# A change to a kernel

A Trainium2 kernel in Tile for eight cores. Each change is traced through the code before it is run; then its result is given, and at the end why.

## The inputs

From the reference program:

~~~python
kernel_name = 'mk_adaln_d1_jaxref_r8_2bd802'
~~~

The reference program's inputs, by name, type and shape, before any split over the cores:

~~~text
L0_attn_x: bfloat16 [8, 512, 128]
L0_attn_Wqkv: bfloat16 [384, 128]
L0_attn_bqkv: bfloat16 [384]
L0_attn_Wout: bfloat16 [128, 128]
L0_attn_bout: bfloat16 [128]
L0_attn_gamma: bfloat16 [128]
L0_attn_beta: bfloat16 [128]
L0_ffn_ln1_w: bfloat16 [128]
L0_ffn_ln1_b: bfloat16 [128]
L0_ffn_w_qkv: bfloat16 [128, 384]
L0_ffn_w_proj: bfloat16 [128, 128]
L0_ffn_ln2_w: bfloat16 [128]
L0_ffn_ln2_b: bfloat16 [128]
L0_ffn_gate_w: bfloat16 [128, 8]
L0_ffn_gate_b: bfloat16 [8]
L0_ffn_w1: bfloat16 [8, 128, 512]
L0_ffn_w2: bfloat16 [8, 512, 128]
L0_c: bfloat16 [8, 128]
L0_wmod: bfloat16 [128, 768]
~~~

## The kernel

This version passes the check below.

~~~python
import numpy as np
import concourse.bass as bass
import concourse.tile as tile
from concourse import mybir
F32 = mybir.dt.float32
BF = mybir.dt.bfloat16
FH = mybir.dt.float16
U32 = mybir.dt.uint32
A = mybir.AluOpType
AF = mybir.ActivationFunctionType
PSUM = bass.MemoryType.PSUM
P = 128
NT = 4
H = 16
HE = 8
NE = 8
ROWS_A = ["bq", "bk", "bv", "bout", "gamma", "beta"]
ROWS_B = ["ln2w", "ln2b", "gate_b"]
RI = {n: i for rows in (ROWS_A, ROWS_B) for i, n in enumerate(rows)}
NR = len(ROWS_A)
SHIFT = 72.0
def input_shard_spec():
    ax = ("core_a", "core_b", "hbm")
    return {"L0_attn_x": (ax, None, None), "L0_c": (ax, None)}
def _consts():
    ident = np.eye(P, dtype=np.float32)
    causal = np.triu(np.ones((64, 64), np.float32))
    causal = np.concatenate([causal, causal], axis=0)
    m16 = (np.arange(P)[:, None] // HE == np.arange(H)[None, :]).astype(np.float32)
    hm = np.repeat(m16.reshape(P, 4, 4).sum(1), P, axis=1)
    bd = np.repeat(m16, HE + 1, axis=1)
    code = np.concatenate([ident * (e + 1) - 1 for e in range(NE)], axis=1)
    iota8 = np.tile(np.arange(NE, dtype=np.float32), (P, 1))
    sel = np.zeros((NR, NR, P), np.float32)
    for r in range(NR):
        sel[r, r] = 1
    f = lambda *t: np.concatenate(t, axis=1).astype(np.float16)
    return f(ident), f(sel.reshape(NR, -1)), f(causal, hm, bd), f(iota8, code)
def kernel(tc, ins, outs):
    nc = tc.nc
    out = outs[0]
    I = {k[3:]: v for k, v in ins.items()}
    x, c = I["attn_x"], I["c"]
    tabs = [nc.inline_tensor(t, name=n) for t, n in zip(_consts(), ("t_id", "t_sel", "t_mask", "t_code"))]
    from contextlib import ExitStack
    with ExitStack() as st:
        cp = st.enter_context(tc.tile_pool(name="cp", bufs=1))
        wk = st.enter_context(tc.tile_pool(name="wk", bufs=3))
        sp = st.enter_context(tc.tile_pool(name="sp", bufs=2, space=PSUM))
        ap = st.enter_context(tc.tile_pool(name="ap", bufs=2, space=PSUM))
        mp = st.enter_context(tc.tile_pool(name="mp", bufs=2, space=PSUM))
        def load(shape, dt, name, src, eng=nc.sync):
            t = cp.tile(shape, dt, name=name)
            eng.dma_start(out=t[:], in_=src)
            return t
        def row(v, r=1):
            return v[:].rearrange("(r d) -> r d", r=r)
        def col(v):
            return v.rearrange("(p o) -> p o", o=1)
        veca = cp.tile([len(ROWS_A), P], BF, name="veca")
        vecb = cp.tile([len(ROWS_B), P], BF, name="vecb")
        nc.gpsimd.memset(vecb[:], 0.0)
        xt = load([P, NT, P], BF, "xt", x[0].rearrange("(t p) d -> p t d", p=P))
        ident_t = load([P, P], FH, "ident", tabs[0][:], nc.scalar)
        ccol = load([P, 1], BF, "ccol", col(c[0]), nc.scalar)
        wq_n = load([P, 3, P], BF, "wq_n", I["attn_Wqkv"].rearrange("(j p) d -> p j d", p=P))
        wmod = load([P, 6 * P], BF, "wmod", I["wmod"][:], nc.scalar)
        nc.sync.dma_start(out=veca[0:3, :], in_=row(I["attn_bqkv"], 3))
        sel_t = load([NR, NR * P], FH, "sel_t", tabs[1][:], nc.scalar)
        nc.sync.dma_start(out=veca[3:4, :], in_=row(I["attn_bout"]))
        nc.sync.dma_start(out=veca[4:5, :], in_=row(I["attn_gamma"]))
        nc.sync.dma_start(out=veca[5:6, :], in_=row(I["attn_beta"]))
        masks = load([P, P * 4 + 64 + 144], FH, "masks", tabs[2][:])
        wo_n = load([P, P], BF, "wo_n", I["attn_Wout"][:])
        lncol = cp.tile([P, 2], BF, name="lncol")
        nc.sync.dma_start(out=lncol[:, 0:1], in_=col(I["ffn_ln1_w"]))
        nc.sync.dma_start(out=lncol[:, 1:2], in_=col(I["ffn_ln1_b"]))
        w2qkv = load([P, 3 * P], BF, "w2qkv", I["ffn_w_qkv"][:])
        wproj = load([P, P], BF, "wproj", I["ffn_w_proj"][:])
        nc.sync.dma_start(out=vecb[0:1, :], in_=row(I["ffn_ln2_w"]))
        nc.sync.dma_start(out=vecb[1:2, :], in_=row(I["ffn_ln2_b"]))
        nc.sync.dma_start(out=vecb[2:3, 0:NE], in_=row(I["ffn_gate_b"]))
        gw = load([P, NE], BF, "gw", I["ffn_gate_w"][:])
        codes = load([P, NE + NE * P], FH, "codes", tabs[3][:])
        w1 = load([P, NE, 512], BF, "w1", I["ffn_w1"].rearrange("e d h -> d e h"))
        w2 = cp.tile([P, 4, NE, P], BF, name="w2")
        for cc in range(4):
            nc.sync.dma_start(out=w2[:, cc], in_=I["ffn_w2"][:, cc * P:(cc + 1) * P, :].rearrange("e p d -> p e d"))
        ident = ident_t[:]
        def sel(r, n=P):
            k = len(ROWS_A) if r in ROWS_A else len(ROWS_B)
            return sel_t[0:k, RI[r] * P:RI[r] * P + n]
        causal = masks[:, 0:64]
        hmd = masks[:, 64:64 + 512].rearrange("p (j t) -> p j t", j=4)
        bd = masks[:, 576:576 + 144]
        iota8 = codes[:, 0:NE]
        code = codes[:, NE:NE + NE * P]
        identb = cp.tile([P, P], BF, name="identb")
        nc.vector.tensor_copy(out=identb[:], in_=ident)
        nhalf = cp.tile([P, 4], F32, name="nhalf")
        nc.gpsimd.memset(nhalf[:], -0.5)
        def mtile(shape, dt=F32):
            return mp.tile(shape, dt, name="m")
        th = cp.tile([P, 1], F32, name="th")
        nc.scalar.activation(th[:], ccol[:], AF.Tanh, scale=0.5)
        sc = cp.tile([P, 1], FH, name="sc")
        nc.vector.scalar_tensor_tensor(out=sc[:], in0=th[:], scalar=1.0, in1=ccol[:], op0=A.add, op1=A.mult)
        wT_p = mtile([P, 3, P], BF)
        for j in range(3):
            nc.tensor.transpose(wT_p[:, j, :], wq_n[:, j, :], identb[:])
        wT = cp.tile([P, 3, P], BF, name="wT")
        nc.scalar.copy(wT[:], wT_p[:])
        modT = mtile([P, 2])
        for j in range(2):
            nc.tensor.matmul(modT[:, j:j + 1], wmod[:, j * P:(j + 1) * P], sc[:], start=(j == 0), stop=(j == 1))
        mods = cp.tile([P, 2], F32, name="mods")
        nc.vector.tensor_scalar(out=mods[:, 0:1], in0=modT[:, 0:1], scalar1=0.5, scalar2=None, op0=A.mult)
        nc.vector.tensor_scalar(out=mods[:, 1:2], in0=modT[:, 1:2], scalar1=0.5, scalar2=1.0, op0=A.mult, op1=A.add)
        scb = cp.tile([P, P], FH, name="scb")
        nc.gpsimd.tensor_copy(out=scb[:], in_=sc[:, 0:1].to_broadcast([P, P]))
        woT = cp.tile([P, P], BF, name="woT")
        mb = cp.tile([P, 4, P], F32, name="mb")
        gg = cp.tile([P, 2, P], F32, name="gg")
        sg = cp.tile([P, 2, P], F32, name="sg")
        gam = cp.tile([P, P], F32, name="gam")
        gbe = cp.tile([P, P], F32, name="gbe")
        cb1 = cp.tile([P, P], F32, name="cb1")
        xb = cp.tile([P, NT, P], F32, name="xb")
        vb = cp.tile([P, 2, P], F32, name="vb")
        def setup2():
            wo_p = mtile([P, P], BF)
            nc.tensor.transpose(wo_p[:], wo_n[:], identb[:])
            nc.scalar.copy(woT[:], wo_p[:])
            mb_p = mtile([P, 4, P])
            nc.tensor.matmul(mb_p[:], scb[:], wmod[:, 2 * P:6 * P], start=True, stop=True)
            nc.scalar.activation(mb[:], mb_p[:], AF.Copy, scale=0.5)
            gsrc = mb[:, 0:4:3, :]
            nc.gpsimd.tensor_scalar(out=sg[:], in0=gsrc, scalar1=0.0, scalar2=2.0, op0=A.is_ge, op1=A.mult)
            nc.gpsimd.tensor_scalar(out=sg[:], in0=sg[:], scalar1=-1.0, scalar2=1.0, op0=A.add, op1=A.mult)
            nc.gpsimd.tensor_tensor(out=gg[:], in0=sg[:], in1=gsrc, op=A.mult)
            nc.gpsimd.tensor_scalar(out=gg[:], in0=gg[:], scalar1=0.25, scalar2=None, op0=A.max)
            nc.gpsimd.tensor_tensor(out=gg[:], in0=sg[:], in1=gg[:], op=A.mult)
            va = wk.tile([P, 2, P], F32, name="va")
            va_p = mtile([P, 2, P])
            for k, r in enumerate(("gamma", "beta")):
                nc.tensor.matmul(va_p[:, k, :], sel(r), veca[:], start=(k == 0), stop=(k == 1))
            nc.scalar.copy(va[:], va_p[:])
            nc.gpsimd.tensor_tensor(out=gam[:], in0=gg[:, 0, :], in1=va[:, 0, :], op=A.mult)
            nc.gpsimd.tensor_tensor(out=gbe[:], in0=gg[:, 0, :], in1=va[:, 1, :], op=A.mult)
            for i in range(NT):
                nc.gpsimd.tensor_tensor(out=xb[:, i, :], in0=xt[:, i, :], in1=gbe[:], op=A.add)
            nc.gpsimd.tensor_scalar(out=cb1[:], in0=mb[:, 2, :], scalar1=1.0, scalar2=1.0, op0=A.add, op1=A.mult)
        def setup3():
            vb_p = mtile([P, 2, P])
            for k, r in enumerate(("ln2w", "ln2b")):
                nc.tensor.matmul(vb_p[:, k, :], sel(r), vecb[:], start=(k == 0), stop=(k == 1))
            nc.scalar.copy(vb[:], vb_p[:])
        def ln_stats(src, eps=1e-5):
            s6 = wk.tile([P, 6], F32, name="s6")
            nc.vector.bn_stats(out=s6[:], in_=src)
            mv = wk.tile([P, 2], F32, name="mv")
            nc.vector.bn_aggr(out=mv[:], in_=s6[:])
            ve = wk.tile([P, 1], F32, name="ve")
            nc.gpsimd.tensor_scalar(out=ve[:], in0=mv[:, 1:2], scalar1=eps, scalar2=None, op0=A.add)
            rs = wk.tile([P, 1], F32, name="rs")
            nc.gpsimd.tensor_tensor(out=rs[:], in0=ve[:], in1=nhalf[:, 0:1], op=A.pow)
            return mv[:, 0:1], rs[:]
        hT = cp.tile([P, NT, P], FH, name="hT")
        qk = cp.tile([P, NT, 2, P], FH, name="qk")
        vones = cp.tile([P, NT, H, 9], FH, name="vones")
        nc.gpsimd.memset(vones[:, :, :, 8:9], 1.0)
        v2 = cp.tile([P, NT, H, 9], FH, name="v2")
        nc.gpsimd.memset(v2[:, :, :, 8:9], 1.0)
        ktok = cp.tile([P, NT, P], FH, name="ktok")
        x1 = cp.tile([P, NT, P], F32, name="x1")
        h2 = cp.tile([P, NT, P], F32, name="h2")
        h2h = cp.tile([P, NT, P], FH, name="h2h")
        q2 = cp.tile([P, NT, P], FH, name="q2")
        k2m = cp.tile([P, NT, 4, P], FH, name="k2m")
        kr = cp.tile([P, 4], F32, name="kr")
        pt = cp.tile([P, NT, NT, H, P], BF, name="pt")
        fin = cp.tile([P, NT, P], BF, name="fin")
        def stage_a(i, mid=None):
            mu, rs = ln_stats(xt[:, i, :])
            xh = wk.tile([P, P], FH, name="xh")
            nc.vector.tensor_scalar(out=xh[:], in0=xt[:, i, :], scalar1=mu, scalar2=rs, op0=A.subtract, op1=A.mult)
            xT = mtile([P, P], FH)
            nc.tensor.transpose(xT[:], xh[:], ident)
            nc.vector.tensor_scalar(out=hT[:, i, :], in0=xT[:], scalar1=mods[:, 1:2], scalar2=mods[:, 0:1], op0=A.mult, op1=A.add)
            if mid:
                mid()
            qkp = mtile([P, 3, P])
            for j, r in enumerate(("bq", "bk")):
                nc.tensor.matmul(qkp[:, j, :], wT[:, j, :], hT[:, i, :], start=(j == 0), stop=False)
                nc.tensor.matmul(qkp[:, j, :], veca[:], sel(r), start=False, stop=False)
            nc.tensor.matmul(qkp[:, 2, :], hT[:, i, :], wT[:, 2, :], start=False, stop=False)
            nc.tensor.matmul(qkp[:, 2, :], sel("bv"), veca[:], start=False, stop=True)
            ee = wk.tile([P, 2, P], F32, name="ee")
            nc.scalar.activation(ee[:], qkp[:, 0:2, :], AF.Exp)
            rr = wk.tile([P, 2, P], F32, name="rr")
            nc.vector.tensor_scalar(out=rr[:], in0=qkp[:, 0:2, :], scalar1=0.0, scalar2=1e-4, op0=A.max, op1=A.add)
            nc.vector.scalar_tensor_tensor(out=qk[:, i], in0=ee[:], scalar=1.0, in1=rr[:], op0=A.min, op1=A.add)
            nc.scalar.copy(vones[:, i, :, 0:8], qkp[:, 2, :].rearrange("p (h f) -> p h f", h=H))
            km = wk.tile([P, 4, P], FH, name="km")
            nc.vector.tensor_tensor(out=km[:], in0=qk[:, i, 1, None, :].to_broadcast([P, 4, P]), in1=hmd, op=A.mult)
            kT = mtile([P, P], FH)
            nc.tensor.transpose(kT[:], qk[:, i, 1, :], ident)
            nc.scalar.copy(ktok[:, i, :], kT[:])
            am = wk.tile([P, 4, 4, 64], BF, name="am", bufs=2)
            for half in range(2):
                sps = sp.tile([P, 2, 8, 64], F32, name="s")
                for s in range(2):
                    for j in range(4):
                        for g2 in range(2):
                            g = 2 * half + g2
                            nc.tensor.matmul(sps[64 * s:64 * s + 64, g2, j, :], km[32 * g:32 * g + 32, j, 64 * s:64 * s + 64],
                                             qk[32 * g:32 * g + 32, i, 0, 64 * s:64 * s + 64], start=True, stop=True)
                nc.vector.tensor_tensor(out=am[:, 2 * half:2 * half + 2], in0=sps[:, :, 0:4, :],
                                        in1=causal[:, None, None, :].to_broadcast([P, 2, 4, 64]), op=A.mult)
            av = ap.tile([P, H, 9], F32, name="acc")
            ss = [1] if i == 0 else [0, 1]
            kv = mtile([P, 2, 144])
            for s in ss:
                for t in range(i):
                    nc.tensor.matmul(kv[:, s, :], ktok[:, t, :], vones[:, t].rearrange("p h f -> p (h f)"), start=(s == ss[0] and t == 0), stop=False)
                if s == 1:
                    nc.tensor.matmul(kv[:, 1, :], ktok[0:64, i, :], vones[0:64, i].rearrange("p h f -> p (h f)"), start=(i == 0), stop=True)
            kvs = wk.tile([P, 2, 144], BF, name="kvs")
            nc.vector.tensor_tensor(out=kvs[:, ss[0]:2, :], in0=kv[:, ss[0]:2, :], in1=bd[:, None, :].to_broadcast([P, len(ss), 144]), op=A.mult)
            for s in range(2):
                r = slice(64 * s, 64 * s + 64)
                if s in ss:
                    nc.tensor.matmul(av[r].rearrange("p h f -> p (h f)"), qk[:, i, 0, r], kvs[:, s, :], start=True, stop=False)
                for h in range(H):
                    nc.tensor.matmul(av[r, h, :], am[r, h // 4, h % 4, :], vones[r, i, h, :], start=(s not in ss and h == 0), stop=(h == H - 1))
            den = wk.tile([P, H], F32, name="den")
            nc.vector.tensor_scalar(out=den[:], in0=av[:, :, 8], scalar1=1e-4 * 8 ** 0.5, scalar2=None, op0=A.add)
            nc.vector.reciprocal(out=den[:], in_=den[:])
            ao = wk.tile([P, H, HE], FH, name="ao")
            nc.vector.tensor_tensor(out=ao[:], in0=av[:, :, 0:8], in1=den[:, :, None].to_broadcast([P, H, HE]), op=A.mult)
            aT_p = mtile([P, P], FH)
            nc.tensor.transpose(aT_p[:], ao[:].rearrange("p h f -> p (h f)"), ident)
            aT = wk.tile([P, P], FH, name="aT")
            nc.vector.tensor_copy(out=aT[:], in_=aT_p[:])
            op = mtile([P, P])
            nc.tensor.matmul(op[:], aT[:], woT[:], start=True, stop=False)
            nc.tensor.matmul(op[:], sel("bout"), veca[:], start=False, stop=True)
            mu, rs = ln_stats(op[:])
            t1 = wk.tile([P, P], F32, name="t1")
            nc.vector.scalar_tensor_tensor(out=t1[:], in0=op[:], scalar=mu, in1=gam[:], op0=A.subtract, op1=A.mult)
            nc.vector.scalar_tensor_tensor(out=x1[:, i, :], in0=t1[:], scalar=rs, in1=xb[:, i, :], op0=A.mult, op1=A.add)
            mu, rs = ln_stats(x1[:, i, :])
            t2 = wk.tile([P, P], F32, name="t2")
            nc.vector.scalar_tensor_tensor(out=t2[:], in0=x1[:, i, :], scalar=mu, in1=cb1[:], op0=A.subtract, op1=A.mult)
            nc.vector.scalar_tensor_tensor(out=h2[:, i, :], in0=t2[:], scalar=rs, in1=mb[:, 1, :], op0=A.mult, op1=A.add)
            nc.gpsimd.tensor_copy(out=h2h[:, i, :], in_=h2[:, i, :])
            mu, rs = ln_stats(h2[:, i, :])
            hh = wk.tile([P, P], FH, name="hh")
            nc.vector.tensor_scalar(out=hh[:], in0=h2[:, i, :], scalar1=mu, scalar2=rs, op0=A.subtract, op1=A.mult)
            hhT = mtile([P, P], FH)
            nc.tensor.transpose(hhT[:], hh[:], ident)
            xnT = wk.tile([P, P], FH, name="xnT")
            nc.vector.tensor_scalar(out=xnT[:], in0=hhT[:], scalar1=lncol[:, 0:1], scalar2=lncol[:, 1:2], op0=A.mult, op1=A.add)
            qp = mtile([P, 3, P])
            nc.tensor.matmul(qp[:, 0, :], w2qkv[:, 0:P], xnT[:], start=True, stop=False)
            nc.tensor.matmul(qp[:, 1, :], w2qkv[:, P:2 * P], xnT[:], start=False, stop=False)
            nc.tensor.matmul(qp[:, 2, :], xnT[:], w2qkv[:, 2 * P:3 * P], start=False, stop=True)
            if i == 0:
                ksum = wk.tile([P, 1], F32, name="ksum")
                nc.vector.tensor_reduce(out=ksum[:], in_=qp[:, 1, :], axis=mybir.AxisListType.X, op=A.add)
                nc.vector.tensor_scalar(out=kr[:, 0:1], in0=ksum[:], scalar1=1.0 / P, scalar2=None, op0=A.mult)
            kc = wk.tile([P, P], FH, name="kc")
            nc.vector.tensor_scalar(out=kc[:], in0=qp[:, 1, :], scalar1=kr[:, 0:1], scalar2=None, op0=A.subtract)
            nc.vector.tensor_tensor(out=k2m[:, i], in0=kc[:, None, :].to_broadcast([P, 4, P]), in1=hmd, op=A.mult)
            nc.vector.tensor_copy(out=q2[:, i, :], in_=qp[:, 0, :])
            nc.vector.tensor_copy(out=v2[:, i, :, 0:8], in_=qp[:, 2, :].rearrange("p (h f) -> p h f", h=H))
        def block(kt, qt):
            for half in range(2):
                sps = sp.tile([P, 2, 4, P], F32, name="s")
                for j in range(4):
                    for g2 in range(2):
                        g = half * 2 + g2
                        nc.tensor.matmul(sps[:, g2, j, :], k2m[32 * g:32 * g + 32, kt, j, :], q2[32 * g:32 * g + 32, qt, :], start=True, stop=True)
                nc.scalar.activation(pt[:, qt, kt, 8 * half:8 * half + 8, :], sps[:].rearrange("p a b q -> p (a b) q"), AF.Exp, bias=-SHIFT, scale=8 ** -0.5)
        def stage_b(i, cc):
            acc = ap.tile([P, H, 9], F32, name="acc")
            for kt in range(NT):
                for h in range(H):
                    nc.tensor.matmul(acc[:, h, :], pt[:, i, kt, h, :], v2[:, kt, h, :], start=(kt == 0 and h == 0), stop=(kt == NT - 1 and h == H - 1))
            den = wk.tile([P, H], F32, name="den")
            nc.vector.reciprocal(out=den[:], in_=acc[:, :, 8])
            ao = wk.tile([P, H, HE], FH, name="ao")
            nc.vector.tensor_tensor(out=ao[:], in0=acc[:, :, 0:8], in1=den[:, :, None].to_broadcast([P, H, HE]), op=A.mult)
            aT_p = mtile([P, P], FH)
            nc.tensor.transpose(aT_p[:], ao[:].rearrange("p h f -> p (h f)"), ident)
            aT = wk.tile([P, P], FH, name="aT")
            nc.vector.tensor_copy(out=aT[:], in_=aT_p[:])
            h3 = ap.tile([P, P], F32, name="acc")
            nc.tensor.matmul(h3[:], aT[:], wproj[:], start=True, stop=False)
            nc.tensor.matmul(h3[:], ident, h2h[:, i, :], start=False, stop=True)
            mu, rs = ln_stats(h3[:])
            t3 = wk.tile([P, P], F32, name="t3")
            nc.vector.scalar_tensor_tensor(out=t3[:], in0=h3[:], scalar=mu, in1=vb[:, 0, :], op0=A.subtract, op1=A.mult)
            xn = wk.tile([P, P], FH, name="xn")
            nc.vector.scalar_tensor_tensor(out=xn[:], in0=t3[:], scalar=rs, in1=vb[:, 1, :], op0=A.mult, op1=A.add)
            xT_p = mtile([P, P], FH)
            nc.tensor.transpose(xT_p[:], xn[:], ident)
            xT = wk.tile([P, P], FH, name="xT3")
            nc.vector.tensor_copy(out=xT[:], in_=xT_p[:])
            lg = mtile([P, NE])
            nc.tensor.matmul(lg[:], xT[:], gw[:], start=True, stop=False)
            nc.tensor.matmul(lg[:], sel("gate_b"), vecb[:, 0:NE], start=False, stop=True)
            lgs = wk.tile([P, NE], F32, name="lgs")
            nc.vector.tensor_copy(out=lgs[:], in_=lg[:])
            mx = wk.tile([P, 8], F32, name="mx")
            nc.vector.max(out=mx[:], in_=lgs[:])
            ix = wk.tile([P, 8], U32, name="ix")
            nc.vector.max_index(out=ix[:], in_max=mx[:], in_values=lgs[:])
            ixf = wk.tile([P, 1], F32, name="ixf")
            nc.vector.tensor_copy(out=ixf[:], in_=ix[:, 0:1])
            dg = wk.tile([P, NE, P], FH, name="dg")
            nc.vector.tensor_scalar(out=dg[:].rearrange("p e t -> p (e t)"), in0=code, scalar1=ixf[:, 0:1], scalar2=0.5, op0=A.is_equal, op1=A.mult)
            oh = wk.tile([P, NE], F32, name="oh")
            nc.vector.tensor_scalar(out=oh[:], in0=iota8, scalar1=ixf[:, 0:1], scalar2=None, op0=A.is_equal)
            xm = wk.tile([P, NE, P], FH, name="xm")
            for hf in range(2):
                xmp = mtile([P, 4, P])
                nc.tensor.matmul(xmp[:], xn[:], dg[:, 4 * hf:4 * hf + 4, :], start=True, stop=True)
                if hf == 0:
                    nc.vector.tensor_copy(out=xm[:, 0:4, :], in_=xmp[:])
                else:
                    nc.scalar.copy(xm[:, 4:8, :], xmp[:])
            hp = mtile([P, 4, P])
            for ch in range(4):
                for e in range(NE):
                    nc.tensor.matmul(hp[:, ch, :], w1[:, e, ch * P:(ch + 1) * P], xm[:, e, :], start=(ch == 0 and e == 0), stop=(ch == 3 and e == NE - 1))
            g = wk.tile([P, 4, P], BF, name="g")
            sq = wk.tile([P, 4, P], F32, name="sq")
            nc.scalar.activation(sq[:], hp[:], AF.Square, scale=2.0)
            nc.vector.tensor_scalar(out=sq[:], in0=sq[:], scalar1=0.044715, scalar2=1.0, op0=A.mult, op1=A.add)
            nc.vector.tensor_tensor(out=sq[:], in0=sq[:], in1=hp[:], op=A.mult)
            nc.scalar.activation(sq[:], sq[:], AF.Tanh, scale=2 * 0.7978845608028654)
            nc.vector.scalar_tensor_tensor(out=g[:], in0=sq[:], scalar=1.0, in1=hp[:], op0=A.add, op1=A.mult)
            ym = wk.tile([P, NE, P], BF, name="ym")
            for hf in range(2):
                yq = mtile([P, 4, P])
                for ch in range(4):
                    nc.tensor.matmul(yq[:], g[:, ch, :], w2[:, ch, 4 * hf:4 * hf + 4, :], start=(ch == 0), stop=(ch == 3))
                nc.vector.tensor_tensor(out=ym[:, 4 * hf:4 * hf + 4, :], in0=yq[:], in1=oh[:, 4 * hf:4 * hf + 4, None].to_broadcast([P, 4, P]), op=A.mult)
            h3 = ap.tile([P, P], F32, name="acc")
            nc.tensor.matmul(h3[:], aT[:], wproj[:], start=True, stop=False)
            nc.tensor.matmul(h3[:], ident, h2h[:, i, :], start=False, stop=False)
            for e in range(NE):
                nc.tensor.matmul(h3[:], ident, ym[:, e, :], start=False, stop=(e == NE - 1))
            t4 = wk.tile([P, P], F32, name="t4")
            nc.vector.tensor_tensor(out=t4[:], in0=h3[:], in1=gg[:, 1, :], op=A.mult)
            nc.vector.tensor_tensor(out=fin[:, i, :], in0=t4[:], in1=x1[:, i, :], op=A.add)
            cc.remote_dma_broadcast_einops(every[:, i], fin[:, i, :], remote_sem=cc.sems[i], repeat="R p f -> S p R f")
            cc.wait_inc(cc.sems[i], 16, acquire=[every[:, i]])
            nc.sync.dma_start(out=out[:, i * P:(i + 1) * P, :].rearrange("r p d -> p r d"), in_=every[:, i])
        stage_a(0, setup2)
        setup3()
        for i in range(1, NT):
            stage_a(i)
        for i in range(NT):
            for kt in range(i + 1):
                if max(kt, i) < NT - 1:
                    block(kt, i)
            for qt in range(i):
                if i < NT - 1:
                    block(i, qt)
        every = cp.tile([P, NT, 8, P], BF, name="every")
        with tc.collective(replica_groups=[list(range(8))], shared_outs=[every[:]], sems=NT) as cc:
            for qt in range(NT):
                for kt in range(NT):
                    if max(kt, qt) == NT - 1:
                        block(kt, qt)
                if qt > 0:
                    stage_b(qt - 1, cc)
            stage_b(NT - 1, cc)
~~~

## The check

Each version is built for the chip and then run in the instruction-level simulator with its race detector on. The run must end, and the outputs must be finite and agree with the reference within bounds. A version can fail by a data race, a semaphore race, a deadlock, NaN or inf, wrong values, a read of memory that it has not written, or a refusal by the build. The simulator fills memory that was never written with NaN and refuses most reads of bytes that still belong to an earlier tile. Tile gives a tile its slot at its first write; tiles of one tag take their slots in the order in which the code first writes them, while other ready work may be reordered; a deadlock over slots is found when the kernel is built.

## Change 1, to the kernel above

~~~diff
--- before.py
+++ after.py
@@ -34,8 +34,15 @@
     sel = np.zeros((NR, NR, P), np.float32)
     for r in range(NR):
         sel[r, r] = 1
+    eps = np.float32(1e-4 * 8 ** 0.5)
+    hi = np.float16(eps)
+    e2 = np.zeros((NR, H, HE + 1), np.float32)
+    e2[0, :, HE] = hi
+    e2[1, :, HE] = eps - np.float32(hi)
+    ones2 = np.zeros((NR, P), np.float32)
+    ones2[0:2] = 1
     f = lambda *t: np.concatenate(t, axis=1).astype(np.float16)
-    return f(ident), f(sel.reshape(NR, -1)), f(causal, hm, bd), f(iota8, code)
+    return f(ident), f(sel.reshape(NR, -1), e2.reshape(NR, -1), ones2), f(causal, hm, bd), f(iota8, code)
 def kernel(tc, ins, outs):
     nc = tc.nc
     out = outs[0]
@@ -45,10 +52,9 @@
     from contextlib import ExitStack
     with ExitStack() as st:
         cp = st.enter_context(tc.tile_pool(name="cp", bufs=1))
-        wk = st.enter_context(tc.tile_pool(name="wk", bufs=3))
+        wk = st.enter_context(tc.tile_pool(name="wk", bufs=4))
         sp = st.enter_context(tc.tile_pool(name="sp", bufs=2, space=PSUM))
-        ap = st.enter_context(tc.tile_pool(name="ap", bufs=2, space=PSUM))
-        mp = st.enter_context(tc.tile_pool(name="mp", bufs=2, space=PSUM))
+        mp = st.enter_context(tc.tile_pool(name="mp", bufs=4, space=PSUM))
         def load(shape, dt, name, src, eng=nc.sync):
             t = cp.tile(shape, dt, name=name)
             eng.dma_start(out=t[:], in_=src)
@@ -66,7 +72,7 @@
         wq_n = load([P, 3, P], BF, "wq_n", I["attn_Wqkv"].rearrange("(j p) d -> p j d", p=P))
         wmod = load([P, 6 * P], BF, "wmod", I["wmod"][:], nc.scalar)
         nc.sync.dma_start(out=veca[0:3, :], in_=row(I["attn_bqkv"], 3))
-        sel_t = load([NR, NR * P], FH, "sel_t", tabs[1][:], nc.scalar)
+        sel_t = load([NR, NR * P + 144 + P], FH, "sel_t", tabs[1][:], nc.scalar)
         nc.sync.dma_start(out=veca[3:4, :], in_=row(I["attn_bout"]))
         nc.sync.dma_start(out=veca[4:5, :], in_=row(I["attn_gamma"]))
         nc.sync.dma_start(out=veca[5:6, :], in_=row(I["attn_beta"]))
@@ -90,6 +96,8 @@
         def sel(r, n=P):
             k = len(ROWS_A) if r in ROWS_A else len(ROWS_B)
             return sel_t[0:k, RI[r] * P:RI[r] * P + n]
+        epsr = sel_t[0:2, NR * P:NR * P + 144]
+        ones2 = sel_t[0:2, NR * P + 144:NR * P + 144 + P]
         causal = masks[:, 0:64]
         hmd = masks[:, 64:64 + 512].rearrange("p (j t) -> p j t", j=4)
         bd = masks[:, 576:576 + 144]
@@ -97,6 +105,8 @@
         code = codes[:, NE:NE + NE * P]
         identb = cp.tile([P, P], BF, name="identb")
         nc.vector.tensor_copy(out=identb[:], in_=ident)
+        lncf = cp.tile([P, 2], F32, name="lncf")
+        nc.gpsimd.tensor_copy(out=lncf[:], in_=lncol[:])
         nhalf = cp.tile([P, 4], F32, name="nhalf")
         nc.gpsimd.memset(nhalf[:], -0.5)
         def mtile(shape, dt=F32):
@@ -180,15 +190,15 @@
         kr = cp.tile([P, 4], F32, name="kr")
         pt = cp.tile([P, NT, NT, H, P], BF, name="pt")
         fin = cp.tile([P, NT, P], BF, name="fin")
-        def stage_a(i, mid=None):
+        def stage_a(i):
             mu, rs = ln_stats(xt[:, i, :])
+            yield 1.5
             xh = wk.tile([P, P], FH, name="xh")
             nc.vector.tensor_scalar(out=xh[:], in0=xt[:, i, :], scalar1=mu, scalar2=rs, op0=A.subtract, op1=A.mult)
             xT = mtile([P, P], FH)
             nc.tensor.transpose(xT[:], xh[:], ident)
-            nc.vector.tensor_scalar(out=hT[:, i, :], in0=xT[:], scalar1=mods[:, 1:2], scalar2=mods[:, 0:1], op0=A.mult, op1=A.add)
-            if mid:
-                mid()
+            nc.scalar.activation(hT[:, i, :], xT[:], AF.Identity, scale=mods[:, 1:2], bias=mods[:, 0:1])
+            yield 1.2
             qkp = mtile([P, 3, P])
             for j, r in enumerate(("bq", "bk")):
                 nc.tensor.matmul(qkp[:, j, :], wT[:, j, :], hT[:, i, :], start=(j == 0), stop=False)
@@ -197,15 +207,17 @@
             nc.tensor.matmul(qkp[:, 2, :], sel("bv"), veca[:], start=False, stop=True)
             ee = wk.tile([P, 2, P], F32, name="ee")
             nc.scalar.activation(ee[:], qkp[:, 0:2, :], AF.Exp)
+            nc.scalar.copy(vones[:, i, :, 0:8], qkp[:, 2, :].rearrange("p (h f) -> p h f", h=H))
             rr = wk.tile([P, 2, P], F32, name="rr")
             nc.vector.tensor_scalar(out=rr[:], in0=qkp[:, 0:2, :], scalar1=0.0, scalar2=1e-4, op0=A.max, op1=A.add)
             nc.vector.scalar_tensor_tensor(out=qk[:, i], in0=ee[:], scalar=1.0, in1=rr[:], op0=A.min, op1=A.add)
-            nc.scalar.copy(vones[:, i, :, 0:8], qkp[:, 2, :].rearrange("p (h f) -> p h f", h=H))
+            yield 1.6
             km = wk.tile([P, 4, P], FH, name="km")
             nc.vector.tensor_tensor(out=km[:], in0=qk[:, i, 1, None, :].to_broadcast([P, 4, P]), in1=hmd, op=A.mult)
             kT = mtile([P, P], FH)
             nc.tensor.transpose(kT[:], qk[:, i, 1, :], ident)
             nc.scalar.copy(ktok[:, i, :], kT[:])
+            yield 0.6
             am = wk.tile([P, 4, 4, 64], BF, name="am", bufs=2)
             for half in range(2):
                 sps = sp.tile([P, 2, 8, 64], F32, name="s")
@@ -217,7 +229,6 @@
                                              qk[32 * g:32 * g + 32, i, 0, 64 * s:64 * s + 64], start=True, stop=True)
                 nc.vector.tensor_tensor(out=am[:, 2 * half:2 * half + 2], in0=sps[:, :, 0:4, :],
                                         in1=causal[:, None, None, :].to_broadcast([P, 2, 4, 64]), op=A.mult)
-            av = ap.tile([P, H, 9], F32, name="acc")
             ss = [1] if i == 0 else [0, 1]
             kv = mtile([P, 2, 144])
             for s in ss:
@@ -227,43 +238,52 @@
                     nc.tensor.matmul(kv[:, 1, :], ktok[0:64, i, :], vones[0:64, i].rearrange("p h f -> p (h f)"), start=(i == 0), stop=True)
             kvs = wk.tile([P, 2, 144], BF, name="kvs")
             nc.vector.tensor_tensor(out=kvs[:, ss[0]:2, :], in0=kv[:, ss[0]:2, :], in1=bd[:, None, :].to_broadcast([P, len(ss), 144]), op=A.mult)
+            yield 1.6
+            av = mtile([P, H, 9])
+            avf = av[:].rearrange("p h f -> p (h f)")
+            nc.tensor.matmul(avf, ones2, epsr, start=True, stop=False)
             for s in range(2):
                 r = slice(64 * s, 64 * s + 64)
                 if s in ss:
-                    nc.tensor.matmul(av[r].rearrange("p h f -> p (h f)"), qk[:, i, 0, r], kvs[:, s, :], start=True, stop=False)
+                    nc.tensor.matmul(avf[r], qk[:, i, 0, r], kvs[:, s, :], start=False, stop=False)
                 for h in range(H):
-                    nc.tensor.matmul(av[r, h, :], am[r, h // 4, h % 4, :], vones[r, i, h, :], start=(s not in ss and h == 0), stop=(h == H - 1))
+                    nc.tensor.matmul(av[r, h, :], am[r, h // 4, h % 4, :], vones[r, i, h, :], start=False, stop=(h == H - 1))
             den = wk.tile([P, H], F32, name="den")
-            nc.vector.tensor_scalar(out=den[:], in0=av[:, :, 8], scalar1=1e-4 * 8 ** 0.5, scalar2=None, op0=A.add)
-            nc.vector.reciprocal(out=den[:], in_=den[:])
+            nc.vector.reciprocal(out=den[:], in_=av[:, :, 8])
             ao = wk.tile([P, H, HE], FH, name="ao")
             nc.vector.tensor_tensor(out=ao[:], in0=av[:, :, 0:8], in1=den[:, :, None].to_broadcast([P, H, HE]), op=A.mult)
+            yield 1.4
             aT_p = mtile([P, P], FH)
             nc.tensor.transpose(aT_p[:], ao[:].rearrange("p h f -> p (h f)"), ident)
             aT = wk.tile([P, P], FH, name="aT")
-            nc.vector.tensor_copy(out=aT[:], in_=aT_p[:])
+            nc.scalar.copy(aT[:], aT_p[:])
             op = mtile([P, P])
             nc.tensor.matmul(op[:], aT[:], woT[:], start=True, stop=False)
             nc.tensor.matmul(op[:], sel("bout"), veca[:], start=False, stop=True)
+            yield 1.0
             mu, rs = ln_stats(op[:])
             t1 = wk.tile([P, P], F32, name="t1")
             nc.vector.scalar_tensor_tensor(out=t1[:], in0=op[:], scalar=mu, in1=gam[:], op0=A.subtract, op1=A.mult)
+            yield 1.5
             nc.vector.scalar_tensor_tensor(out=x1[:, i, :], in0=t1[:], scalar=rs, in1=xb[:, i, :], op0=A.mult, op1=A.add)
             mu, rs = ln_stats(x1[:, i, :])
             t2 = wk.tile([P, P], F32, name="t2")
             nc.vector.scalar_tensor_tensor(out=t2[:], in0=x1[:, i, :], scalar=mu, in1=cb1[:], op0=A.subtract, op1=A.mult)
+            yield 1.8
             nc.vector.scalar_tensor_tensor(out=h2[:, i, :], in0=t2[:], scalar=rs, in1=mb[:, 1, :], op0=A.mult, op1=A.add)
+            mu, rs = ln_stats(h2[:, i, :])
             nc.gpsimd.tensor_copy(out=h2h[:, i, :], in_=h2[:, i, :])
-            mu, rs = ln_stats(h2[:, i, :])
+            yield 1.8
             hh = wk.tile([P, P], FH, name="hh")
             nc.vector.tensor_scalar(out=hh[:], in0=h2[:, i, :], scalar1=mu, scalar2=rs, op0=A.subtract, op1=A.mult)
             hhT = mtile([P, P], FH)
             nc.tensor.transpose(hhT[:], hh[:], ident)
             xnT = wk.tile([P, P], FH, name="xnT")
-            nc.vector.tensor_scalar(out=xnT[:], in0=hhT[:], scalar1=lncol[:, 0:1], scalar2=lncol[:, 1:2], op0=A.mult, op1=A.add)
+            nc.scalar.activation(xnT[:], hhT[:], AF.Identity, scale=lncf[:, 0:1], bias=lncf[:, 1:2])
+            yield 1.3
             qp = mtile([P, 3, P])
-            nc.tensor.matmul(qp[:, 0, :], w2qkv[:, 0:P], xnT[:], start=True, stop=False)
-            nc.tensor.matmul(qp[:, 1, :], w2qkv[:, P:2 * P], xnT[:], start=False, stop=False)
+            nc.tensor.matmul(qp[:, 1, :], w2qkv[:, P:2 * P], xnT[:], start=True, stop=False)
+            nc.tensor.matmul(qp[:, 0, :], w2qkv[:, 0:P], xnT[:], start=False, stop=False)
             nc.tensor.matmul(qp[:, 2, :], xnT[:], w2qkv[:, 2 * P:3 * P], start=False, stop=True)
             if i == 0:
                 ksum = wk.tile([P, 1], F32, name="ksum")
@@ -271,9 +291,10 @@
                 nc.vector.tensor_scalar(out=kr[:, 0:1], in0=ksum[:], scalar1=1.0 / P, scalar2=None, op0=A.mult)
             kc = wk.tile([P, P], FH, name="kc")
             nc.vector.tensor_scalar(out=kc[:], in0=qp[:, 1, :], scalar1=kr[:, 0:1], scalar2=None, op0=A.subtract)
+            nc.scalar.copy(q2[:, i, :], qp[:, 0, :])
             nc.vector.tensor_tensor(out=k2m[:, i], in0=kc[:, None, :].to_broadcast([P, 4, P]), in1=hmd, op=A.mult)
-            nc.vector.tensor_copy(out=q2[:, i, :], in_=qp[:, 0, :])
-            nc.vector.tensor_copy(out=v2[:, i, :, 0:8], in_=qp[:, 2, :].rearrange("p (h f) -> p h f", h=H))
+            nc.scalar.copy(v2[:, i, :, 0:8], qp[:, 2, :].rearrange("p (h f) -> p h f", h=H))
+            yield 1.0
         def block(kt, qt):
             for half in range(2):
                 sps = sp.tile([P, 2, 4, P], F32, name="s")
@@ -282,8 +303,10 @@
                         g = half * 2 + g2
                         nc.tensor.matmul(sps[:, g2, j, :], k2m[32 * g:32 * g + 32, kt, j, :], q2[32 * g:32 * g + 32, qt, :], start=True, stop=True)
                 nc.scalar.activation(pt[:, qt, kt, 8 * half:8 * half + 8, :], sps[:].rearrange("p a b q -> p (a b) q"), AF.Exp, bias=-SHIFT, scale=8 ** -0.5)
+                yield 1.0
         def stage_b(i, cc):
-            acc = ap.tile([P, H, 9], F32, name="acc")
+            last = i >= NT - 1
+            acc = mtile([P, H, 9])
             for kt in range(NT):
                 for h in range(H):
                     nc.tensor.matmul(acc[:, h, :], pt[:, i, kt, h, :], v2[:, kt, h, :], start=(kt == 0 and h == 0), stop=(kt == NT - 1 and h == H - 1))
@@ -291,16 +314,19 @@
             nc.vector.reciprocal(out=den[:], in_=acc[:, :, 8])
             ao = wk.tile([P, H, HE], FH, name="ao")
             nc.vector.tensor_tensor(out=ao[:], in0=acc[:, :, 0:8], in1=den[:, :, None].to_broadcast([P, H, HE]), op=A.mult)
+            yield 2.4
             aT_p = mtile([P, P], FH)
             nc.tensor.transpose(aT_p[:], ao[:].rearrange("p h f -> p (h f)"), ident)
             aT = wk.tile([P, P], FH, name="aT")
             nc.vector.tensor_copy(out=aT[:], in_=aT_p[:])
-            h3 = ap.tile([P, P], F32, name="acc")
+            h3 = mtile([P, P])
             nc.tensor.matmul(h3[:], aT[:], wproj[:], start=True, stop=False)
             nc.tensor.matmul(h3[:], ident, h2h[:, i, :], start=False, stop=True)
+            yield 1.0
             mu, rs = ln_stats(h3[:])
             t3 = wk.tile([P, P], F32, name="t3")
             nc.vector.scalar_tensor_tensor(out=t3[:], in0=h3[:], scalar=mu, in1=vb[:, 0, :], op0=A.subtract, op1=A.mult)
+            yield 1.5
             xn = wk.tile([P, P], FH, name="xn")
             nc.vector.scalar_tensor_tensor(out=xn[:], in0=t3[:], scalar=rs, in1=vb[:, 1, :], op0=A.mult, op1=A.add)
             xT_p = mtile([P, P], FH)
@@ -310,18 +336,13 @@
             lg = mtile([P, NE])
             nc.tensor.matmul(lg[:], xT[:], gw[:], start=True, stop=False)
             nc.tensor.matmul(lg[:], sel("gate_b"), vecb[:, 0:NE], start=False, stop=True)
-            lgs = wk.tile([P, NE], F32, name="lgs")
-            nc.vector.tensor_copy(out=lgs[:], in_=lg[:])
+            yield 1.2
             mx = wk.tile([P, 8], F32, name="mx")
-            nc.vector.max(out=mx[:], in_=lgs[:])
+            nc.vector.max(out=mx[:], in_=lg[:])
             ix = wk.tile([P, 8], U32, name="ix")
-            nc.vector.max_index(out=ix[:], in_max=mx[:], in_values=lgs[:])
-            ixf = wk.tile([P, 1], F32, name="ixf")
-            nc.vector.tensor_copy(out=ixf[:], in_=ix[:, 0:1])
+            nc.vector.max_index(out=ix[:], in_max=mx[:], in_values=lg[:])
             dg = wk.tile([P, NE, P], FH, name="dg")
-            nc.vector.tensor_scalar(out=dg[:].rearrange("p e t -> p (e t)"), in0=code, scalar1=ixf[:, 0:1], scalar2=0.5, op0=A.is_equal, op1=A.mult)
-            oh = wk.tile([P, NE], F32, name="oh")
-            nc.vector.tensor_scalar(out=oh[:], in0=iota8, scalar1=ixf[:, 0:1], scalar2=None, op0=A.is_equal)
+            nc.vector.tensor_scalar(out=dg[:].rearrange("p e t -> p (e t)"), in0=code, scalar1=ix[:, 0:1], scalar2=None, op0=A.is_equal)
             xm = wk.tile([P, NE, P], FH, name="xm")
             for hf in range(2):
                 xmp = mtile([P, 4, P])
@@ -330,51 +351,70 @@
                     nc.vector.tensor_copy(out=xm[:, 0:4, :], in_=xmp[:])
                 else:
                     nc.scalar.copy(xm[:, 4:8, :], xmp[:])
+            oh = wk.tile([P, NE], F32, name="oh")
+            nc.vector.tensor_scalar(out=oh[:], in0=iota8, scalar1=ix[:, 0:1], scalar2=1.0 if last else 0.5, op0=A.is_equal, op1=A.mult)
+            yield 2.0
             hp = mtile([P, 4, P])
             for ch in range(4):
                 for e in range(NE):
                     nc.tensor.matmul(hp[:, ch, :], w1[:, e, ch * P:(ch + 1) * P], xm[:, e, :], start=(ch == 0 and e == 0), stop=(ch == 3 and e == NE - 1))
             g = wk.tile([P, 4, P], BF, name="g")
-            sq = wk.tile([P, 4, P], F32, name="sq")
-            nc.scalar.activation(sq[:], hp[:], AF.Square, scale=2.0)
-            nc.vector.tensor_scalar(out=sq[:], in0=sq[:], scalar1=0.044715, scalar2=1.0, op0=A.mult, op1=A.add)
-            nc.vector.tensor_tensor(out=sq[:], in0=sq[:], in1=hp[:], op=A.mult)
-            nc.scalar.activation(sq[:], sq[:], AF.Tanh, scale=2 * 0.7978845608028654)
-            nc.vector.scalar_tensor_tensor(out=g[:], in0=sq[:], scalar=1.0, in1=hp[:], op0=A.add, op1=A.mult)
+            yield 2.2
+            if last:
+                nc.scalar.activation(g[:], hp[:], AF.Gelu_apprx_tanh)
+            else:
+                sq = wk.tile([P, 4, P], F32, name="sq")
+                nc.scalar.activation(sq[:], hp[:], AF.Square)
+                nc.vector.scalar_tensor_tensor(out=sq[:], in0=sq[:], scalar=1.0 / 0.044715, in1=hp[:], op0=A.add, op1=A.mult)
+                nc.scalar.activation(sq[:], sq[:], AF.Tanh, scale=0.044715 * 0.7978845608028654)
+                nc.vector.scalar_tensor_tensor(out=g[:], in0=sq[:], scalar=1.0, in1=hp[:], op0=A.add, op1=A.mult)
+            yield 1.5
             ym = wk.tile([P, NE, P], BF, name="ym")
             for hf in range(2):
                 yq = mtile([P, 4, P])
                 for ch in range(4):
                     nc.tensor.matmul(yq[:], g[:, ch, :], w2[:, ch, 4 * hf:4 * hf + 4, :], start=(ch == 0), stop=(ch == 3))
-                nc.vector.tensor_tensor(out=ym[:, 4 * hf:4 * hf + 4, :], in0=yq[:], in1=oh[:, 4 * hf:4 * hf + 4, None].to_broadcast([P, 4, P]), op=A.mult)
-            h3 = ap.tile([P, P], F32, name="acc")
-            nc.tensor.matmul(h3[:], aT[:], wproj[:], start=True, stop=False)
-            nc.tensor.matmul(h3[:], ident, h2h[:, i, :], start=False, stop=False)
+                if hf == 0:
+                    nc.vector.tensor_tensor(out=ym[:, 0:4, :], in0=yq[:], in1=oh[:, 0:4, None].to_broadcast([P, 4, P]), op=A.mult)
+                else:
+                    nc.scalar.activation(ym[:, 4:8, :], yq[:], AF.Copy, scale=1.0 if last else 0.5)
+            yield 2.4
+            mo = mtile([P, P])
+            nc.tensor.matmul(mo[:], aT[:], wproj[:], start=True, stop=False)
+            nc.tensor.matmul(mo[:], ident, h2h[:, i, :], start=False, stop=False)
             for e in range(NE):
-                nc.tensor.matmul(h3[:], ident, ym[:, e, :], start=False, stop=(e == NE - 1))
+                nc.tensor.matmul(mo[:], ident if e < 4 else dg[:, e, :], ym[:, e, :], start=False, stop=(e == NE - 1))
             t4 = wk.tile([P, P], F32, name="t4")
-            nc.vector.tensor_tensor(out=t4[:], in0=h3[:], in1=gg[:, 1, :], op=A.mult)
+            nc.vector.tensor_tensor(out=t4[:], in0=mo[:], in1=gg[:, 1, :], op=A.mult)
             nc.vector.tensor_tensor(out=fin[:, i, :], in0=t4[:], in1=x1[:, i, :], op=A.add)
             cc.remote_dma_broadcast_einops(every[:, i], fin[:, i, :], remote_sem=cc.sems[i], repeat="R p f -> S p R f")
             cc.wait_inc(cc.sems[i], 16, acquire=[every[:, i]])
             nc.sync.dma_start(out=out[:, i * P:(i + 1) * P, :].rearrange("r p d -> p r d"), in_=every[:, i])
-        stage_a(0, setup2)
-        setup3()
-        for i in range(1, NT):
-            stage_a(i)
-        for i in range(NT):
-            for kt in range(i + 1):
-                if max(kt, i) < NT - 1:
-                    block(kt, i)
-            for qt in range(i):
-                if i < NT - 1:
-                    block(i, qt)
+            yield 1.0
+        def blocks(todo):
+            for kt, qt in todo:
+                yield from block(kt, qt)
+        def merge(tasks):
+            tasks = [[t, k, g] for k, (t, g) in enumerate(tasks)]
+            while tasks:
+                tk = min(tasks)
+                try:
+                    tk[0] += next(tk[2])
+                except StopIteration:
+                    tasks.remove(tk)
+        def once(fn):
+            fn()
+            yield 1.0
         every = cp.tile([P, NT, 8, P], BF, name="every")
+        A0, SK = 16.0, 4.5
         with tc.collective(replica_groups=[list(range(8))], shared_outs=[every[:]], sems=NT) as cc:
-            for qt in range(NT):
-                for kt in range(NT):
-                    if max(kt, qt) == NT - 1:
-                        block(kt, qt)
-                if qt > 0:
-                    stage_b(qt - 1, cc)
-            stage_b(NT - 1, cc)
+            early = [(kt, qt) for n in range(NT - 1) for kt, qt in [(k, n) for k in range(n + 1)] + [(n, q) for q in range(n)]]
+            tasks = [(SK * i, stage_a(i)) for i in range(NT)]
+            tasks += [(2.6, once(setup2)), (10.0, once(setup3))]
+            for n in range(NT - 1):
+                tasks.append((A0 + SK * n, blocks([(k, n) for k in range(n + 1)] + [(n, q) for q in range(n)])))
+            tb = A0 + SK * (NT - 1)
+            for q in range(NT):
+                tasks.append((tb + 1.9 * q, blocks([(k, q) for k in range(NT) if max(k, q) == NT - 1])))
+                tasks.append((tb + 1.9 * (q + 1) + (6.0 if q == NT - 1 else 0), stage_b(q, cc)))
+            merge(tasks)
~~~

### Trace

1. The hunks, in order.
 - `_consts`: adds `e2` (6 by 144) and `ones2` (6 by 128) to the `t_sel` table.
 - Pools: `wk` goes from 3 to 4 buffers, the `ap` pool goes away, and `mp` goes from 2 to 4.
 - `sel_t` widens to 768+144+128 columns. New views are `epsr` and `ones2`; new tile is `lncf`.
 - `stage_a` becomes a generator. ScalarE takes `hT`, `aT`, `xnT`, `q2` and `v2`. `av` moves to tag `m` and is seeded by a matmul. `qp` matmuls are reordered.
 - `block` becomes a generator with one yield per half.
 - `stage_b` becomes a generator. `lgs` and `ixf` go, `ix` serves as a scalar, `dg` loses its 0.5, the last tile uses `Gelu_apprx_tanh`, and half of `ym` is masked through `dg`.
 - The driver: `merge` interleaves the tasks by virtual time, all inside the collective.

2. PSUM space. An `sp` tile `[P, 2, 8, 64]` F32 is 4096 bytes, two banks, times 2 gives 4 banks. Tag `m` is at most 512 F32, one bank, times 4. The total is 8 of 8, which fits.

3. SBUF space. The `cp` loads and weights come to 27366 bytes per partition. The setup tiles add 10278. The `hT` to `every` group adds 91408 (`pt` alone is 65536), for 129052 in all. The `wk` large tags sum to 17984, times 4 is 71936, plus `am` at 2 × 2048 = 4096. Small padded tags add about 1280. The sum is near 206400, against about 208 KiB. It fits.

4. The seed in `av`. Does `start=False` on every later matmul add correctly? `nc.tensor.matmul(avf, ones2, epsr, start=True, stop=False)` covers all 128 partitions and 144 columns. The Trainium skill's PSUM page says a first matmul clears the bits of bank and quadrants and sets its own columns, and later ones add. Rows 0 and 1 of `e2` give eps in column 8 and zero elsewhere, so the former `den` addition is replaced. The order on TensorE is program order. Closed.

5. Operands. `lncf` is written by a copy of `lncol` before its first read. `max` and `max_index` read `lg` in PSUM; only one tensor input of `max_index` is in PSUM, since `mx` is in SBUF. `ix[:, 0:1]` is a U32 pointer scalar; the Trainium skill's VectorE page allows any 4-byte dtype, converted on load. No GpSimd line gains a PSUM operand.

6. The factors. `dg` is now a 0/1 diagonal, so `hp` is h itself instead of h/2. The new `sq` chain gives (h² + 1/0.044715)·h, and the tanh scale 0.044715·0.79788 restores the usual argument. `g` is then 2·gelu, and 0.5 in `oh` or in the `ym` copy fixes it. For the last tile, gelu is whole and the factors are 1.0. Experts 4 to 7 are masked by `dg[:, e, :]` as the stationary operand, a diagonal matrix. Values agree.

7. Slots of tag `m`. Does a held tile's last read wait for a later tile of the same tag? `op` ends at `t1`, `h3` at `t3`, `lg` at `max_index`, `hp` at `g`, `av` and `acc` at `ao`. None of those chains needs an `m` tile written later in the code than the holder. No cycle appears from these lines.

8. Merge order, stage A. `merge` always steps the task with the smallest time, then adds the yielded value. Since the code's order is now this order, every read must be traced after its writer. `stage_a(0)` segments begin at 0, 1.5, 2.7, 4.3, 4.9, 6.5, 7.9, 8.9, 10.4, 12.2, 14.0, 15.3. `setup2` at 2.6 precedes `woT` at 7.9, and `gam` at 8.9. `k2m[:, 0]`, `q2` and `v2` are written at 15.3; the n=0 blocks start at 16. Stage 1 ends its writing segment at 19.8, its blocks start at 20.5; stage 2 at 24.3 against 25.0; stage 3 at 28.8 against 29.5. `kr` is written at 15.3 and next read at 19.8. `vb` at 10.0 precedes every `stage_b`. All hold.

9. Merge order, `pt`. `stage_b(q)` starts at `tb + 1.9 * (q + 1)` with tb = 16 + 13.5 = 29.5, so 31.4, 33.3, 35.2 and, with the extra 6.0, 43.1. Its first segment, before any yield, reads `pt[:, i, kt, h, :]` for all four kt and all sixteen heads. The writers are the blocks. For kt=3, qt=0 the two halves run at 29.5 and 30.5, before 31.4. For n=0 the halves are at 16 and 17; for n=1 there are three blocks, six halves, 20.5 to 25.5. These precede.

10. Does the n=2 task finish in time? It starts at 25.0 and holds five blocks in the order (0,2), (1,2), (2,2), (2,0), (2,1), each of two halves one unit apart.
 - (0,2): 25, 26.
 - (1,2): 27, 28.
 - (2,2): 29, 30.
 - (2,0): 31, 32.
 - (2,1): 33, 34.
 Block (2,0) writes `pt[:, 0, 2, 0:8]` at 31 and `pt[:, 0, 2, 8:16]` at 32. `stage_b(0)` is stepped at 31.4, between them. Its matmuls over kt=2, h=8..15 are therefore emitted before the only instruction that writes those bytes.

11. Does anything else write them, or order the read later? `pt` is a `cp` tile with one buffer and no memset; only `block` writes it. A dependency follows traced order, so the later `AF.Exp` write becomes a write after read and waits for the matmuls. The read cannot move behind it. `stage_b(1)` at 33.3 repeats the fault with `pt[:, 1, 2, 8:16]`, written at 34. `stage_b(2)` at 35.2 and `stage_b(3)` are clear.

12. Weighing. Read and write are ordered, so there is no race, and no semaphore or slot cycle is involved. The fault is independent of scheduling: `acc` for heads 8 to 15 of tile 0 takes bytes that nobody has written. The bytes hold the simulator's NaN fill, so NaN in the output is the second reading of the same fault; the unwritten read comes first. The forecast is a read of never-written memory.

Verdict before the run: it reads memory that it has not written, or goes out of bounds (chance of passing: 3 in 100).

### Result

The version read memory that it had not written, or went out of bounds.

~~~text
concourse.bass_interp.WorkerFailure: Worker process crashed during simulation: 1 (exit code 1), 2 (exit code 1), 3 (exit code 1), 4 (exit code 1), 5 (exit code 1), 6 (exit code 1), 7 (exit code 1), 8 (exit code 1)
Worker 1 raised RuntimeError: Attempt to read data for sbuf tensor pt_196 (id: 51) accessed memory that's uninitialized
(The other workers' errors are in this exception's `raised`, and on stderr.)
~~~

## Trying a fix

Steps 10 and 11 found this: the uninitialized bytes of `pt_196` are likely `pt[:, 0, 2, 8:16]`, first read at 31.4. A repair must put `(n, q)` blocks before the readers; doing so inside the n=2 list covers `stage_b(0)` and `stage_b(1)` without moving a start time.

~~~diff
--- before.py
+++ after.py
@@ -413,5 +413,5 @@
             tasks += [(2.6, once(setup2)), (10.0, once(setup3))]
             for n in range(NT - 1):
-                tasks.append((A0 + SK * n, blocks([(k, n) for k in range(n + 1)] + [(n, q) for q in range(n)])))
+                tasks.append((A0 + SK * n, blocks([(n, q) for q in range(n)] + [(k, n) for k in range(n + 1)])))
             tb = A0 + SK * (NT - 1)
             for q in range(NT):
~~~

Block (2,0) now runs at 25 and 26, (2,1) at 27 and 28, and the last half of (2,2) at 34. `stage_b` starts at 31.4, 33.3, 35.2 and 43.1 follow all their writers. Tile counts and the order of tags `m` and `wk` stay. Left over are faults the early stop hid: `ix` as a U32 scalar, `Gelu_apprx_tanh` and its bounds. A pass is likely. Chance of passing: 87 in 100.

The patched version passed the check.

The run confirms that the reordered n=2 list clears the uninitialized read and that the version's later lines pass the check, though the patched version was not run on a chip. The patch cures the fault and adds no start time. It gives up the early place of `(0,2)`, `(1,2)` and `(2,2)`. The edited line also builds the n=1 list, where `(1,0)` now comes first; its six halves still run from 20.5 to 25.5, before every `stage_b`. The order still rests on chosen times; a later start in the `stage_b` line would also mend it.

## Why change 1 failed

The code decides this: Tile orders accesses by traced order, and `merge` sets that order from hand-chosen start times and yields. In the kernel before the change, straight-line loops traced every block of a row before its `stage_b`.

A chip would be harmed too: the matmuls would consume stale SBUF bytes. Not run.

The trace in hindsight. The forecast was right, and by the right cause. Step 10 decided it, on the start rule of step 9. The space sums of steps 2 and 3 recount correctly.

Step 8 has one false phrase: `kr` "next read at 19.8". `kc` in `stage_a(0)` reads `kr[:, 0:1]` in the same segment at 15.3, after its write, so nothing breaks.

The second instance in step 11 is absent from the patched version, where the halves of `(2,1)` fall at 27 and 28. The failing run stops too early to confirm the values in step 6; the patched version keeps those lines and passed.

To carry over. When straight-line tracing is replaced by an interleaving driven by estimated times, compute the emission time of each segment and check that every segment that reads follows the segments that write the bytes it reads, because a read traced before its only writer gets no wait on it. The rest of a producer's task may come later, as `(2,2)` does after `stage_b(0)` has started in the patched version.
